# A change to a kernel

A Trainium2 kernel in raw Bass. Each change is traced through the code before it is run; then its result is given, and at the end why.

## The inputs

From the reference program:

~~~python
kernel_name = 'mk_gnn_ffn_d1_gnn_r32_88c1e4'
~~~

The reference program's inputs, by name, type and shape:

~~~text
x: float32 [3125, 256]
src: int32 [53125]
dst: int32 [53125]
L0_gnn_weight: float32 [256, 256]
L0_gnn_bias: float32 [256]
L0_ffn_U_i: float32 [256, 256]
L0_ffn_V_i: float32 [256, 256]
L0_ffn_b_i: float32 [256]
L0_ffn_U_f: float32 [256, 256]
L0_ffn_V_f: float32 [256, 256]
L0_ffn_b_f: float32 [256]
L0_ffn_U_c: float32 [256, 256]
L0_ffn_V_c: float32 [256, 256]
L0_ffn_b_c: float32 [256]
L0_ffn_U_o: float32 [256, 256]
L0_ffn_V_o: float32 [256, 256]
L0_ffn_b_o: float32 [256]
~~~

## The kernel

This version passes the check below. Parts that the changes do not touch are left out, as marked.

~~~python
from contextlib import ExitStack
import concourse.bass as bass
from concourse import mybir
F32 = mybir.dt.float32
I32 = mybir.dt.int32
U32 = mybir.dt.uint32
F16 = mybir.dt.float16
ALU = mybir.AluOpType
ACT = mybir.ActivationFunctionType
AX_X = mybir.AxisListType.X
P = 128
EPS = 1e-5
NODE_BLOCK = 125
RUN = 5
# ... lines 15 to 23 left out
def kernel_body(nc, x, src, dst, dst_src, w_gnn, b_gnn, U_i, V_i, b_i, U_c, V_c, b_c, U_o, V_o, b_o, out):
# ... lines 25 to 30 left out
    NB = NODE_BLOCK
    BLOCKS = N // NB
# ... lines 33 to 63 left out
    ORDER_S = [(FIRST_GROUP + g) % GROUPS_S for g in range(GROUPS_S)]
    ORDER = [RUN * s + r for s in ORDER_S for r in range(RUN)]
    with ExitStack() as ctx:
# ... lines 67 to 77 left out
        at = [0]
        def early(parts, n, dt=F32):
            a = gx_flat[0:parts, at[0]:at[0] + n]
            at[0] += n
# ... lines 82 to 86 left out
        assert at[0] <= RUN * MT * CHUNKS
        at[0] = RUN * MT * CHUNKS
# ... lines 89 to 92 left out
        assert at[0] <= COUNTS_AT
        W16 = early(P, DH * D, F16).rearrange("p (a d h) -> p a d h", a=2, d=DH)
        first_row = early(EDGE_ROWS, ROW_PARTS)
        before = early(EDGE_ROWS, -(-ROW_PARTS * NW // 2), F16)[:, 0:ROW_PARTS * NW].rearrange("p (q w) -> p q w", q=ROW_PARTS)
# ... lines 97 to 111 left out
        assert at[0] <= COUNTS_AT + COUNTS_LEN
# ... lines 113 to 118 left out
        at[0] = 0
        def general(n, dt=F32):
            at[0] += n
            a = h_flat[0:EDGE_ROWS, at[0] - n:at[0]]
# ... lines 123 to 158 left out
        h16 = sb("h16", [P, 2, HH, CHUNKS], F16)
# ... lines 160 to 163 left out
        rstd = sb("rstd", [NB, BLOCKS])
        var_eps = sb("var_eps", [NB, BLOCKS])
        sd = sb("sd", [NB, BLOCKS])
        newton = sb("newton", [NB, BLOCKS])
# ... lines 168 to 268 left out
        e_start = sem("e_start")
        e_seed = sem("e_seed")
        e_ps = sem("e_ps")
        e_gate = sem("e_gate")
        e_hc = sem("e_hc")
        e_ig = sem("e_ig")
        e_c = sem("e_c")
        e_tc = sem("e_tc")
        e_hi = sem("e_hi")
        e_h = sem("e_h")
        e_lo = sem("e_lo")
        g_in = sem("g_in")
        g_seq = sem("g_seq")
        g_src_copied = sem("g_src_copied")
        g_rows_ready = sem("g_rows_ready")
        g_rows_in = [[sem(f"g_rows_in{r}_{b}") for b in range(2)] for r in range(-(-BLOCKS // G_RUN))]
        g_hot_ready = sem("g_hot_ready")
        g_used = sem("g_used")
        starts_zero = sem("starts_zero")
        start_ready = sem("start_ready")
        ig_ps = [sem(f"ig_ps{i}") for i in range(2)]
        o_ps = [sem(f"o_ps{i}") for i in range(2)]
        bits_set = sem("bits_set")
        ig_seed = [sem(f"ig_seed{i}") for i in range(2)]
        o_seed = [sem(f"o_seed{i}") for i in range(2)]
        ig_gate = [sem(f"ig_gate{i}") for i in range(2)]
        o_gate = [sem(f"o_gate{i}") for i in range(2)]
        hc_ready = [sem(f"hc_ready{i}") for i in range(2)]
        ig_ready = [sem(f"ig_ready{i}") for i in range(2)]
        c_ready = [sem(f"c_ready{i}") for i in range(2)]
        tc_ready = [sem(f"tc_ready{i}") for i in range(2)]
        h_ready = [sem(f"h_ready{i}") for i in range(2)]
        hi_ready = [sem(f"hi_ready{i}") for i in range(2)]
        lo_ready = [sem(f"lo_ready{i}") for i in range(2)]
        edge_set = sem("edge_set")
        waits_passed = sem("waits_passed")
        near_ready = sem("near_ready")
        near_ps = sem("near_ps")
        far_ready = sem("far_ready")
        x1_back = sem("x1_back")
        hT_ready = sem("hT_ready")
        out_ready = sem("out_ready")
        out_done = sem("out_done")
        out_again = sem("out_again")
        DONE = 3 * STEPS - RUN * FIRST_GROUP
        LAST_ROUND = DONE - STEPS
        POST = DONE - HIDDEN
        def slot_of(t):
            return (t - 1 + RUN * FIRST_GROUP) % STEPS
        def ends_round(t):
            return slot_of(t) == STEPS - 1 and t < DONE
        def c_before(t):
            return C_START if slot_of(t) == 0 else slot_of(t) % RUN
        def c_after(t):
            return C_START if ends_round(t) else (slot_of(t) + 1) % RUN
        def at_gx(t):
            return (t - 1) % STEPS
        def h_before(t):
            return h_start[:, :, :] if slot_of(t) == 0 else h_after(t - 1)
        def h_after(t):
            if ends_round(t):
                return h_start[:, :, :]
            return h_states[:, slot_of(t), :, :]
        def cols_after(t, q):
            c0, c1 = COLS[q]
            return (c0 + 1, min(c1 + 1, CHUNKS)) if ends_round(t) else (c0, c1)
        def h_step(t):
            return h_states[:, bass.ds(t, 1), :, :].rearrange("p t m k -> p (t m) k")
        def out_parts(t, q):
            step = t - LAST_ROUND - (2 if q == 1 else 3)
            parts = [(step, 1 - q)] if step >= 0 else []
            if (t, q) == (DONE, 1):
                parts += [(STEPS - 2, 1), (STEPS - 1, 0), (STEPS - 1, 1)]
            return parts
        LAST_OUTS = (1, 1)
        OUT_ALL = [(step, d) for step in range(STEPS) for d in range(HH)]
        PRODUCTS = [(0, 0), (1, 0), (0, 1)]
        SUM_AFTER = 4
        assert FULL == HIDDEN
        FINISH_AT, NORM_AT, TURN_AT, HIGH_AT, LOW_AT = 36, 55, 53, 54, 63
# ... lines 349 to 356 stand in the diff
            if w in last:
                return BLOCKS - len(last) + last.index(w)
            if place != FINISH_AT:
                for b, later in enumerate(FIRST_LATER):
                    if w == b * BLOCKS + place + later:
                        return b
            b, rest = divmod(w - place, BLOCKS)
            first = 0 if place == FINISH_AT else len(FIRST_LATER)
            return b if rest == 0 and first <= b < BLOCKS - len(last) else None
        ROUND = 3.0 * 2.0 ** 22
        PAIRS = 11
        BATCHES = [(TB * b, TB * b + TB) for b in range(PAIRS)] + [(b, b + 1) for b in range(TB * PAIRS, BLOCKS)]
        UNITS = MT // 2
        def batch_of(b):
            return (b // TB, b % TB) if b < TB * PAIRS else (b - PAIRS * (TB - 1), 0)
        def out_group(w):
# ... lines 373 to 380 stand in the diff
                if b in last:
                    return last[b][u]
                at = FIRST_GATES + FIRST_GATES_STEP * u if b == 0 else (j1 - 1) * BLOCKS + GATES_AT + GATES_STEP * u
                return at + (1 if out else 0)
            return [(b, (j0, j1), u) for b, (j0, j1) in enumerate(BATCHES) for u in range(UNITS)
                    if w == place(b, j1, u)]
        E_SEED, E_PRODUCTS, E_GATE, E_OUT, E_OUT_GATE, E_TANH, E_CELL, E_STATE = 1, 7, 8, 13, 14, 17, 18, 25
# ... lines 388 to 402 stand in the diff
                    return t
            return 0
        def early_cols(t):
            n = CHUNKS - 1 if ends_round(t) else CHUNKS
            return slice(0, n), slice(CHUNKS - n, CHUNKS)
        def z_by_pool(j):
            return j >= 11 and j % 2 == 1
        def zs_pool(j):
            return sum(z_by_pool(u) for u in range(j + 1))
        def low_by_dve(t):
            return t >= 9 and t % 2 == 1
        def lows_dve(t):
            return sum(low_by_dve(u) for u in range(t + 1))
        def lows_act(t):
            return t + 1 - lows_dve(t)
        PLACE_KEYS, TURN_KEYS = (4, 8, 15), (6, 11, 18)
        HOTS_FROM, HOTS_LATER = 7, 3
        WARM_FIRST, WARM_EACH = 14, 1
        HOTS_AHEAD = 3
        FIRST_HOTS = OUTS + HOTS_AHEAD
        def first_hots(j):
            return range(max(0, 2 * (j - HOTS_FROM)), min(max(0, 2 * (j - HOTS_FROM + 1)), OUTS))
        def first_counts(j):
            return first_hots(j - HOTS_LATER)
        def windows_of(k):
            g, i = divmod(k, OUTS)
            return g * WINDOWS + min(HOT_WINDOWS * i, WINDOWS)
        def gates_bank(unit):
            return bank[4] if unit >= PAIRS * UNITS and unit < len(BATCHES) * UNITS and unit % 2 == 0 else bank[6]
        def tiles_of(eng, one):
            one(0, 0)
            with eng.Fori(0, (EDGE_COLS - 3) // 2) as i:
                one(i * 2 + 1, 1)
                one(i * 2 + 2, 0)
            one(EDGE_COLS - 2, 1)
            one(EDGE_COLS - 1, 0)
        uv_parts = [(n, u, w, w16) for u, (w, w16) in enumerate(((U_sb, U16), (V_sb, V16))) for n in range(3)]
        def where_far(eng, general_blocks, rounds, outputs, first=None):
            eng.wait_ge(far_ready, 1)
            with eng.If(eng.value_load(far_i[0:1, 0:1], min_val=0, max_val=1) > 0):
                if first:
                    first()
                with eng.If(eng.value_load(open_i[0:1, 0:1], min_val=0, max_val=1) > 0):
                    general_blocks()
                if rounds:
                    with eng.Fori(0, CHUNKS) as r:
                        rounds(r * STEPS + POST, r + 1)
                if outputs:
                    outputs()
        block = ctx.enter_context(nc.Block())
        @block.sync
        def _(sp):
            x_steps = x.rearrange("(c t) d -> c t d", t=STEPS)
            x1_steps = x1_dram.rearrange("(c t) d -> c t d", t=STEPS)
            out_steps = out.rearrange("(c t) d -> c t d", t=STEPS)
            dst_by_rows = dst.rearrange("(r c) -> r c", c=EDGE_COLS)
            for p0, p1 in SPLIT:
                sp.dma_start(dst_rows[p0:p1, :], dst_by_rows[p0:p1, :]).then_inc(dst_rows_in, 16)
            def load_x(c):
                js = slice(c * X_CHUNK, (c + 1) * X_CHUNK)
                for p0, p1 in SPLIT:
                    sp.dma_start(x_sb[p0:p1, js, :], x_steps[p0:p1, js, :]).then_inc(x_in[c], 16)
            load_x(0)
            load_x(1)
            sp.wait_ge(rows_known, 1)
            load_x(2)
            sp.wait_ge(win_edges_in[0], 16)
            for c in range(3, BLOCKS // X_CHUNK):
                load_x(c)
            for in_ in win_edges_in:
                sp.wait_ge(in_, 16)
            for n, (U, V, b) in enumerate(((U_i, V_i, b_i), (U_c, V_c, b_c), (U_o, V_o, b_o))):
                sp.dma_start(U_sb[:, :, n, :], U.rearrange("(a p) h -> p a h", p=P)).then_inc(weights_in, 16)
                sp.dma_start(V_sb[:, :, n, :], V.rearrange("(a p) h -> p a h", p=P)).then_inc(weights_in, 16)
                with nc.allow_non_contiguous_dma("bias columns"):
                    sp.dma_start(gb[:, n, :], b.rearrange("(a p) -> p a", p=P)).then_inc(weights_in, 16)
            sp.wait_ge(later_set, LATER)
            sp.wait_ge(line_low_act, lows_act(BLOCKS - 1))
            sp.wait_ge(line_low_dve, lows_dve(BLOCKS - 1))
            sp.dma_start(h_dram.rearrange("(j p) f -> p j f", p=NB), line).then_inc(line_stored, 16)
# ... lines 483 to 515 left out
        def _(pool):
# ... lines 517 to 566 left out
            def first_norm(j):
                pool.wait_ge(rstd_ready, 1 + [j < j1 for j0, j1 in NORMS].index(True))
                pool.wait_ge(zT_ps, j - 3)
                nc.gpsimd.tensor_scalar(z[:, j % 4, :], x_sb[:, j, :], rstd[:, j:j + 1], shift[:, j:j + 1],
# ... lines 571 to 590 left out
            def root(turn, j):
                y, t, v = rstd[:, j:j + 1], newton[:, j:j + 1], var_eps[:, j:j + 1]
# ... lines 593 to 611 left out
            for j in range(1, HIDDEN + 4):
# ... lines 613 to 617 left out
                if j - 1 < BLOCKS - 1:
                    root(j - 1, ORDER[j - 1])
# ... lines 620 to 676 left out
        def _(act):
# ... lines 678 to 681 left out
            def deviation(n):
# ... lines 683 to 685 left out
                nc.scalar.activation(sd[:, j0:j1], var_eps[:, j0:j1], ACT.Sqrt).then_inc(sqrt_ready, 1)
            def first_norm(j):
# ... lines 688 to 690 left out
                nc.scalar.activation(z[:, j % 4, :], x_sb[:, j, :], ACT.Identity, bias=shift[:, j:j + 1],
                                     scale=rstd[:, j:j + 1]).then_inc(z_ready, 1)
# ... lines 693 to 753 left out
            def gates_out(at, n):
# ... lines 755 to 758 left out
                for half in range(2):
                    m = tile % MT
                    nc.scalar.activation(
                        gx[:, at:at + n, m, :],
# ... lines 763 to 792 left out
            for w in range(PLACES_END):
# ... lines 794 to 803 left out
                t = early_turn(w, E_SEED)
                if t:
                    early_seed(t, 0, 2 * HH)
                t = early_turn(w, E_GATE)
# ... lines 808 to 810 left out
                t = early_turn(w, E_OUT_GATE)
                if t:
                    early_gate(t, 2 * HH, MT)
                t = early_turn(w, E_TANH)
# ... lines 815 to 818 left out
                t = block_at(w, HIGH_AT)
# ... lines 820 to 877 left out
            def general_block(j):
# ... lines 879 to 882 left out
                for u in range(UNITS):
                    gates_out(ORDER.index(j), 1)
# ... lines 885 to 921 left out
        def _(pe):
# ... lines 923 to 1023 left out
            def gates_x(n_blocks, buf, turned):
# ... lines 1025 to 1031 left out
                if at_unit == PAIRS * UNITS + 1:
# ... lines 1033 to 1078 left out
            for w in range(PLACES_END):
# ... lines 1080 to 1089 left out
                t = early_turn(w, E_PRODUCTS)
                if t:
                    early_products(t, 0, 2 * HH)
                if w == FULL_PARTS[E_LOW]:
                    early_low()
                t = early_turn(w, E_OUT)
# ... lines 1096 to 1115 left out
                t = block_at(w, TURN_AT)
# ... lines 1117 to 1124 left out
            def multiply(q, m0, m1, to, part, last):
                c0, c1 = COLS[q]
                n = c1 - c0
                v_part, h_part = part
# ... lines 1129 to 1135 left out
            def full_products(q, turn, hi_seen, lo_seen):
# ... lines 1137 to 1141 left out
                for part in PRODUCTS[:2]:
                    multiply(q, 0, 2 * HH, ps_g[q], part, False)
# ... lines 1144 to 1217 left out
        def _(dve):
# ... lines 1219 to 1228 left out
            def to_root(j0, j1):
                return nc.vector.tensor_scalar(var_eps[:, j0:j1], mv[:, j0:j1, 1], EPS, None, ALU.add)
# ... lines 1231 to 1260 left out
            def chunk_deviation(n):
                js = slice(*NORMS[n])
                ve, y, r = var_eps[:, js], rstd[:, js], newton[:, js]
# ... lines 1264 to 1338 left out
                    dve.wait_ge(keys_ready, k // OUTS + 1)
                if k >= RING:
                    dve.wait_ge(count_ps, windows_of(k - RING + 1))
                pairs = kp[:, k, :, :].rearrange("p a (h g) -> p (a h) g", g=2)
                of = [P, HOT_WINDOWS, P, 2]
                nc.vector.tensor_tensor(hots[:, k % RING, :, :, :, :].rearrange("p a h n g -> p (a h) n g"),
                                        iota[:, :, :].unsqueeze(1).to_broadcast(of),
                                        pairs.unsqueeze(2).to_broadcast(of), ALU.is_equal).then_inc(hot_ready, 1)
            rows_ps = bank[7][0:WIN_ROWS, 0:WIN_BATCHES]
            dve.wait_ge(w_in, 32)
            extreme(0, w_sb)
            dve.wait_ge(before_ps, 1)
            nc.vector.tensor_scalar(row_i, rows_ps, 1.0, 0.0, ALU.subtract, ALU.max).then_inc(rows_known, 1)
            counted_op(nc.vector.tensor_scalar(row_f, rows_ps, 1.0, 0.0, ALU.subtract, ALU.max))
            largest(0, 1)
            chunk_stats(0, 2)
            dve.wait_ge(consts, CONSTS)
            top(0, 1, bank[4], 1)
            chunk_stats(2, 3)
            scales(0, 1, 6, bank[4], 1)
            chunk_stats(3, 5)
            chunk_to_root(0)
            chunk_stats(5, 7)
            chunk_deviation(0)
            split_weights()
            window_starts(0)
            def zT_low(t):
                dve.wait_ge(zT_hi, t + 1)
                nc.vector.tensor_tensor(zT[:, t % 3, 1, :, :],
                                        bank[5 + t % 2][:, 0:DH * NB].rearrange("p (d n) -> p d n", d=DH),
                                        zT[:, t % 3, 0, :, :], ALU.subtract).then_inc(zT_ready, 1)
            def line_low(t):
                dve.wait_ge(line_hi, t + 1)
                nc.vector.tensor_tensor(line[:, t, 0:D], bank[t % 2][0:NB, 0:D], line[:, t, D:2 * D],
                                        ALU.subtract).then_inc(line_low_dve, 1)
            for j in range(BLOCKS + 3):
                if j < BLOCKS:
                    zT_low(j)
                if j >= 3 and low_by_dve(j - 3):
                    line_low(j - 3)
                if j == 0:
                    chunk_stats(7, 10)
                if j == 1:
                    window_starts(1)
                    chunk_to_root(1)
                if j == 2:
                    chunk_deviation(1)
                    window_starts(2)
                if j == 3:
                    chunk_stats(10, 13)
                if j in PLACE_KEYS:
                    edge_places(PLACE_KEYS.index(j))
                if j == 5:
                    chunk_stats(13, 15)
                    chunk_to_root(2)
                if j == 7:
                    chunk_deviation(2)
                if 9 <= j < 12:
                    chunk_stats(15 + 3 * (j - 9), 18 + 3 * (j - 9))
                if j == 12:
                    chunk_stats(24, 25)
                    chunk_to_root(3)
                if j == 13:
                    chunk_deviation(3)
                for k in first_hots(j):
                    one_hots(k)
            for k in range(OUTS, FIRST_HOTS):
                one_hots(k)
            def finish(j, turn):
                if turn == 0:
                    dve.wait_ge(scales_ready, 1)
                dve.wait_ge(sum_ps, turn + 1)
                number = ps_sum[turn % 2][0:NB, D:D + 1]
                link(nc.vector.tensor_scalar(inv[:, :], number, 1.0, w_scale[0:NB, 0:1], ALU.max, ALU.mult))
                link(nc.vector.reciprocal(inv[:, :], inv[:, :]))
                nc.vector.scalar_tensor_tensor(out=x_sb[:, j, :], in0=ps_sum[turn % 2][0:NB, 0:D], scalar=inv[:, 0:1],
                                               in1=x_sb[:, j, :], op0=ALU.mult, op1=ALU.add).then_inc(x1_ready, 1)
                dve.wait_ge(x1_ready, turn + 1)
                link(nc.vector.bn_stats(stats[:, j, :], x_sb[:, j, :]))
                link(nc.vector.bn_aggr(mv[:, j, :], stats[:, j, :]))
# ... lines 1419 to 1430 stand in the diff
                nc.vector.tensor_tensor(y, y, t, ALU.mult).then_inc(root_ready, 1)
            def second_norm(j, turn):
                if turn == BLOCKS - 1:
                    last_root(j)
                dve.wait_ge(root_ready, turn + 1)
                if turn >= 2:
                    dve.wait_ge(z2T_ps, turn - 1)
                nc.vector.tensor_scalar(z2[:, turn % 2, :], x_sb[:, j, :], mv[:, j, 0:1], rstd[:, j:j + 1],
                                        ALU.subtract, ALU.mult).then_inc(z2_ready, 1)
            def second_low(turn, buf, pos):
                dve.wait_ge(z2T_hi, turn + 1)
                nc.vector.tensor_tensor(z2T[:, buf, 1, :, pos, :],
                                        ps_zT[:, 0:DH * NB].rearrange("p (d n) -> p d n", d=DH),
                                        z2T[:, buf, 0, :, pos, :], ALU.subtract).then_inc(z2T_ready, 1)
            def count_covered():
                def key_test(to, value, op):
                    link(nc.vector.tensor_scalar(to.rearrange("p (k g) -> p k g", g=HOT_WINDOWS), kp[:, :, KEY, :],
                                                 value, None, op))
                key_test(inside, 0.0, ALU.is_ge)
                key_test(low_key, float(KEYS), ALU.is_lt)
                link(nc.vector.tensor_tensor(inside, inside, low_key, ALU.mult))
                nc.vector.tensor_reduce(covered[:, :], inside, AX_X, ALU.add).then_inc(covered_ready, 1)
            def uv_extreme(n, w):
                if n == 1:
                    dve.wait_ge(halved, 7)
                extreme(n, w[:, :, :, :].rearrange("p d n h -> p (d n h)"))
            weights_work = {2: lambda: uv_extreme(1, U_sb),
                            14: lambda: uv_extreme(2, V_sb),
                            15: lambda: largest(1, 3),
                            32: lambda: top(1, 3, ps_zT, 2),
                            50: lambda: scales(1, 3, 13, ps_zT, 2),
                            52: lambda: x_scales(),
                            145: count_covered}
            def early_cell(t):
                dve.wait_ge(e_gate, 2 * t - 1)
                nc.vector.scalar_tensor_tensor(out=ig_w, in0=gate_w[:, 0:HH, :], scalar=1.0,
                                               in1=gate_w[:, HH:2 * HH, :], op0=ALU.add, op1=ALU.mult
                                               ).then_inc(e_ig, 1)
                dve.wait_ge(e_hc, t)
                dve.wait_ge(e_ig, t)
                of, to = early_cols(t)
                nc.vector.scalar_tensor_tensor(out=c_st[:, c_after(t), :, to], in0=hc_w[:, :, of], scalar=0.5,
                                               in1=ig_w[:, :, of], op0=ALU.mult, op1=ALU.add).then_inc(e_c, 1)
            def early_state(t):
                dve.wait_ge(e_tc, t)
                of, to = early_cols(t)
                state = nc.vector.scalar_tensor_tensor(out=h16[:, 0, :, to], in0=gate_w[:, 2 * HH:MT, of], scalar=1.0,
                                                       in1=tc_w[:, :, of], op0=ALU.add, op1=ALU.mult)
                if not ends_round(t):
                    state.then_inc(e_hi, 1)
                    return
                state.then_inc(e_start, 1)
                nc.vector.memset(h16[:, 0, :, 0:1], 0.0).then_inc(e_start, 1)
                dve.wait_ge(e_start, 4)
                nc.vector.sem_inc(e_hi, 1)
            def early_exact(t):
                if t == HIDDEN:
                    dve.wait_ge(line_stored, 16)
                to = h_after(t) if t == HIDDEN else h_start[:, :, :]
                nc.vector.scalar_tensor_tensor(out=to, in0=gate_w[:, 2 * HH:MT, :], scalar=1.0, in1=tc_w,
                                               op0=ALU.add, op1=ALU.mult).then_inc(e_h, 1)
                if t + 1 < FULL:
                    return
                dve.wait_ge(e_hi, t)
                dve.wait_ge(e_h, t - SHARP + 2)
                nc.vector.tensor_tensor(h16[:, 1, :, :], to, h16[:, 0, :, :], ALU.subtract).then_inc(e_lo, 1)
            UV_LOW = {64: 0, 71: 1, 77: 2, 128: 3, 152: 4, 165: 5}
            for w in range(PLACES_END):
                group, pos, _ = out_group(w + WINDOWS)
                if pos == 0 and group + HOTS_AHEAD < GROUPS:
                    one_hots(group + HOTS_AHEAD)
                if w in weights_work:
                    weights_work[w]()
                b = block_at(w, FINISH_AT)
                if b is not None:
                    finish(ORDER[b], b)
                b = block_at(w, NORM_AT)
                if b is not None:
                    second_norm(ORDER[b], b)
                b = block_at(w, LOW_AT)
                if b is not None:
                    batch, at_b = batch_of(b)
                    second_low(b, batch % 2, at_b)
                if w in UV_LOW:
                    n = UV_LOW[w]
                    m, u, w_from, w16 = uv_parts[n]
                    dve.wait_ge(uv_hi, n + 1)
                    nc.vector.scalar_tensor_tensor(out=w16[:, 1, :, m * H:(m + 1) * H], in0=w_from[:, :, m, :],
                                                   scalar=w_scale[:, 1 + u:2 + u],
                                                   in1=w16[:, 0, :, m * H:(m + 1) * H], op0=ALU.mult,
                                                   op1=ALU.subtract).then_inc(uv_split, 1)
# ... lines 1522 to 1527 stand in the diff
                t = early_turn(w, E_LOW)
                if SHARP - 1 <= t < FULL:
                    early_exact(t)
                if w == FULL_PARTS[E_STATE]:
                    early_exact(FULL)
            def new_part(q, turn):
                n = COLS[q][1] - COLS[q][0]
                dve.wait_ge(hc_ready[q], turn)
                dve.wait_ge(ig_gate[q], turn)
                nc.vector.scalar_tensor_tensor(out=ig[:, q, :, 0:n], in0=gate[:, q, 0:HH, 0:n], scalar=1.0,
                                               in1=gate[:, q, HH:2 * HH, 0:n], op0=ALU.add, op1=ALU.mult
                                               ).then_inc(ig_ready[q], 1)
            def cell(q, turn, c, c0, c1):
                dve.wait_ge(ig_ready[q], turn)
                nc.vector.scalar_tensor_tensor(out=c_st[:, c, :, c0:c1], in0=hc[:, q, :, 0:c1 - c0], scalar=0.5,
                                               in1=ig[:, q, :, 0:c1 - c0], op0=ALU.mult, op1=ALU.add
                                               ).then_inc(c_ready[q], 1)
            def state(q, to, n):
                return nc.vector.scalar_tensor_tensor(out=to, in0=gate[:, q, 2 * HH:MT, 0:n], scalar=1.0,
                                                      in1=tc[:, q, :, 0:n], op0=ALU.add, op1=ALU.mult)
            def state_next(q, t):
                c0, c1 = cols_after(t, q)
                n = c1 - c0
                h = h_after(t)
                dve.wait_ge(tc_ready[q], t - HIDDEN)
                if t == DONE:
                    nc.vector.sem_inc(hi_ready[q], 1)
                    state(q, h[:, :, c0:c1], n).then_inc(h_ready[q], 1)
                    return
                if not ends_round(t):
                    state(q, h16[:, 0, :, c0:c1], n).then_inc(hi_ready[q], 1)
                    state(q, h[:, :, c0:c1], n).then_inc(h_ready[q], 1)
                    return
                dve.wait_ge(o_ps[q], t - HIDDEN)
                if q == 0:
                    counted_edge(nc.vector.memset(h16[:, 0, :, 0:1], 0.0))
                    counted_edge(state(0, h[:, :, c0:c1], n))
                    counted_edge(state(0, h16[:, 0, :, c0:c1 - 1], n - 1))
                else:
                    counted_edge(state(1, h16[:, 0, :, c0:c1], n))
                    counted_edge(nc.vector.tensor_copy(h16[:, 0, :, c0 - 1:c0], h[:, :, c0 - 1:c0]))
                dve.wait_ge(edge_set, edges_set[0])
                nc.vector.sem_inc(hi_ready[q], 1)
                if q == 0:
                    nc.vector.sem_inc(h_ready[0], 1)
                else:
                    state(1, h[:, :, c0:c1], n).then_inc(h_ready[1], 1)
            def state_low(q, t):
                c0, c1 = COLS[q]
                dve.wait_ge(h_ready[q], t - HIDDEN)
                dve.wait_ge(hi_ready[q], t - HIDDEN)
                nc.vector.tensor_tensor(h16[:, 1, :, c0:c1], h_after(t)[:, :, c0:c1], h16[:, 0, :, c0:c1],
                                        ALU.subtract).then_inc(lo_ready[q], 1)
            edges_set = [0]
            def counted_edge(ins):
                ins.then_inc(edge_set, 1)
                edges_set[0] += 1
            def cell_gap():
                for half in range(2):
                    dve.wait_ge(c_ready[half], POST)
                counted_op(nc.vector.tensor_tensor(gap[:, 1, :, :], c_st[:, c_after(DONE), :, 0:CHUNKS - 1],
                                                   c_st[:, C_START, :, 1:CHUNKS], ALU.subtract))
            outs = [0]
            def add_out(step, d):
                n = outs[0]
                outs[0] += 1
                dve.wait_ge(hT_ready, n + 1)
                cols = slice(d * P, (d + 1) * P)
                nc.vector.scalar_tensor_tensor(out=x_sb[:, step, cols], in0=ps_out[n % len(ps_out)][0:CHUNKS, 0:P],
                                               scalar=0.5, in1=x_sb[:, step, cols], op0=ALU.mult, op1=ALU.add
                                               ).then_inc(out_ready, 1)
            dve.wait_ge(sum_ps, BLOCKS)
            link(nc.vector.memset(h_start[:, :, 0:1], 0.0))
            for q in range(2):
                nc.vector.sem_inc(lo_ready[q], 1)
            for t in range(HIDDEN + 1, DONE + 1):
                n = t - HIDDEN
                def cell_after(q):
                    cell(q, n, c_after(t), *cols_after(t, q))
                if t == LAST_ROUND + 2:
# ... lines 1608 to 1737 left out
~~~

## The check

Each version is built for the chip and then run in the instruction-level simulator with its race detector on. The run must end, and the outputs must be finite and agree with the reference within bounds. A version can fail by a data race, a semaphore race, a deadlock, NaN or inf, wrong values, a read of memory that it has not written, or a refusal by the build. The simulator fills memory that was never written with NaN and refuses most reads of bytes that still belong to an earlier tile.

## Change 1, to the kernel above

~~~diff
--- before.py
+++ after.py
@@ -349,8 +349,9 @@
         GATES_AT, GATES_STEP = 62, 8
         FIRST_LATER = (5, 5, 3)
         FIRST_GATES, FIRST_GATES_STEP, FIRST_TURN_LATER = 92, 7, 3
-        LAST_AT = {FINISH_AT: (583, 605, 630), NORM_AT: (597, 616, 632), TURN_AT: (600, 618, 637),
-                   HIGH_AT: (601, 619, 638), LOW_AT: (604, 621, 640)}
+        LAST_AT = {FINISH_AT: (583, 605, 630), NORM_AT: (597, 616, 633), TURN_AT: (600, 618, 634),
+                   HIGH_AT: (601, 619, 634), LOW_AT: (604, 621, 636)}
+        LAST_ROOT_AT = 631
         PLACES_END = 650
         def block_at(w, place):
             last = LAST_AT[place]
@@ -373,8 +374,8 @@
             g, i = divmod(w, WINDOWS)
             return (g * OUTS + i // HOT_WINDOWS, i % HOT_WINDOWS,
                     i % HOT_WINDOWS == HOT_WINDOWS - 1 or i == WINDOWS - 1)
-        LAST_GATES = {PAIRS: (606, 610, 615), PAIRS + 1: (623, 626, 629), PAIRS + 2: (639, 642, 643)}
-        LAST_GATES_OUT = {PAIRS: (607, 611, 616), PAIRS + 1: (624, 627, 630), PAIRS + 2: (640, 643, 644)}
+        LAST_GATES = {PAIRS: (606, 610, 615), PAIRS + 1: (623, 626, 630), PAIRS + 2: (635, 637, 638)}
+        LAST_GATES_OUT = {PAIRS: (607, 611, 616), PAIRS + 1: (624, 628, 630), PAIRS + 2: (636, 638, 640)}
         def gates_at(w, out=False):
             last = LAST_GATES_OUT if out else LAST_GATES
             def place(b, j1, u):
@@ -388,15 +389,19 @@
         E_LOW = 26
         LAST_PARTS = {E_SEED: 0, E_PRODUCTS: 1, E_GATE: 2, E_CELL: 3, E_OUT: 4, E_OUT_GATE: 5, E_TANH: 6, E_STATE: 8,
                       E_LOW: 10}
-        LAST_TURNS = {21: 609, 22: 620, 23: 631}
-        FULL_PARTS = {E_SEED: 637, E_PRODUCTS: 638, E_LOW: 640, E_GATE: 641, E_CELL: 642, E_OUT: 643, E_OUT_GATE: 644,
-                      E_TANH: 644, E_STATE: 646}
+        LAST_TURNS = {21: 609, 22: 620, 23: 627}
+        PARTS_22 = {**LAST_PARTS, E_LOW: 9}
+        PARTS_23 = {E_SEED: 0, E_PRODUCTS: 2, E_GATE: 2, E_CELL: 4, E_OUT: 4, E_OUT_GATE: 4, E_TANH: 5, E_STATE: 5,
+                    E_LOW: 7}
+        PARTS_OF = {21: LAST_PARTS, 22: PARTS_22, 23: PARTS_23}
+        FULL_PARTS = {E_SEED: 633, E_PRODUCTS: 633, E_LOW: 635, E_GATE: 635, E_CELL: 637, E_OUT: 638, E_OUT_GATE: 640,
+                      E_TANH: 637, E_STATE: 642}
         def early_turn(w, part):
             for t in range(1, HIDDEN + 1):
                 if t == FULL:
                     at = FULL_PARTS[part]
                 else:
-                    at = LAST_TURNS[t] + LAST_PARTS[part] if t in LAST_TURNS else (t + 3) * BLOCKS + 5 + part
+                    at = LAST_TURNS[t] + PARTS_OF[t][part] if t in LAST_TURNS else (t + 3) * BLOCKS + 5 + part
                     if t == 1 and part < E_STATE:
                         at += FIRST_TURN_LATER
                 if w == at:
@@ -1419,12 +1424,14 @@
                 link(to_root(j, j + 1))
                 nc.vector.tensor_scalar(rstd[:, j:j + 1].bitcast(I32), var_eps[:, j:j + 1].bitcast(I32), -0.5,
                                         float(RSQRT_GUESS), ALU.mult, ALU.add).then_inc(guess_ready, 1)
-            def last_root(j):
+            def last_root_begun(j):
                 y, t, v = rstd[:, j:j + 1], newton[:, j:j + 1], var_eps[:, j:j + 1]
                 dve.wait_ge(guess_ready, BLOCKS)
                 for three in (3.0, 12.0):
                     link(nc.vector.tensor_scalar(t, y, v, y, ALU.mult, ALU.mult))
                     link(nc.vector.tensor_scalar(y, t, -three, y, ALU.add, ALU.mult))
+            def last_root(j):
+                y, t, v = rstd[:, j:j + 1], newton[:, j:j + 1], var_eps[:, j:j + 1]
                 link(nc.vector.tensor_scalar(t, y, v, y, ALU.mult, ALU.mult))
                 link(nc.vector.tensor_scalar(t, t, -0.5 / 4096.0, 1.5 / 16.0, ALU.mult, ALU.add))
                 dve.wait_ge(root_ready, BLOCKS - 1)
@@ -1522,6 +1529,8 @@
                 t = early_turn(w, E_CELL)
                 if t:
                     early_cell(t)
+                if w == LAST_ROOT_AT:
+                    last_root_begun(ORDER[BLOCKS - 1])
                 t = early_turn(w, E_STATE)
                 if t:
                     early_state(t)
~~~

### Trace

1. Hunks in order.
 - `LAST_AT`: the last block's places become norm 633, turn 634, high 634, low 636 (`z2`, `z2T`, `ps_zT`). `LAST_ROOT_AT = 631` is new.
 - `LAST_GATES` and `LAST_GATES_OUT`: batches 12 and 13 move (`gx`, banks 4 and 6).
 - Turn tables: turn 23 starts at 627, with `PARTS_22`, `PARTS_23` and `PARTS_OF`. `FULL_PARTS` is rewritten (`gate_w`, `tc_w`, `c_st`, `h16`, sems `e_*`).
 - `last_root` is split into `last_root_begun` and the remainder (`rstd`, `newton`, `var_eps`, `guess_ready`).
 - The DVE loop calls `last_root_begun` at w = 631.

2. Constants. `chunk_stats(24, 25)` and `j < BLOCKS` fit BLOCKS = 25. PAIRS = 11 with TB = 2 covers blocks 0 to 21, and batches 11, 12, 13 hold blocks 22, 23, 24. Turns 21, 22, 23 are in `LAST_TURNS` and FULL = HIDDEN = 24. Every `PARTS_OF[t]` has keys 21, 22, 23 and every part key, so no lookup fails. UNITS = 3 fits the three-place tuples.

3. Root split. Can the first two iterations read an unwritten guess? `finish` for block 24 runs at w = 630 and ends with `.then_inc(guess_ready, 1)`. At 631 `last_root_begun` does `dve.wait_ge(guess_ready, BLOCKS)`, the 25th increment. Its four ops are each in `link(...)`, as before. `second_norm` at 633 calls `last_root`, which redefines `y` and `t` and uses `v`, also redefined. Between them on this queue stand cell 23 (631) and state 23 (632), which touch `c_st`, `ig_w` and `h16`. Pool's `root` is limited by `j - 1 < BLOCKS - 1`, so column `ORDER[24]` is not its work. Operands are unchanged, so the split is sound.

4. Norm chain of block 24. DVE norm 633, PE turn 634, ACT high 634, DVE low 636, PE gates 635. PE's first gates unit precedes DVE's place 636 in number only, since places order one queue each. Could it cycle? DVE before 636 needs ACT high (634), which needs PE turn (634), which needs DVE 633. `early_exact(23)` at 634 waits on `e_hi` and `e_h`, which DVE raises itself. No printed edge needs PE's unit at 635 before DVE's 636.

5. Gate banks by `gates_bank`: unit 36 bank 4, 37 bank 6, 38 bank 4, 39 bank 6, 40 bank 4, 41 bank 6. Evacuation places are 624, 628, 630, 636, 638, 640. Unit 41 (PE 638) reuses bank 6 after unit 39, evacuated at 636; unit 40 (637) reuses bank 4 after 38, evacuated at 630. In both pairs the evacuation precedes the reuse in place number. The actual waits of `gates_x` are left out.

6. `gx` rows. Turn 23 seeds at 627 from `at_gx(23)` = 22, whose gates leave at 607, 611, 616. Turn 24 seeds at 633 from 23, whose gates leave at 624, 628, 630. Both are earlier on the same ACT queue; the seed's own waits are not printed.

7. Turn 23 with start 627: seed 627, products 629, gate 629, cell 631, out 631, out gate 631, tanh 632, state 632, low 634. On ACT the out gate (631) still precedes the tanh (632). Turn 22 has its exact state at 629 and cell 23 follows on DVE at 631, so the tanh of 23, which needs the cell of 23, cannot overwrite `tc_w` under `early_exact(22)`. The out gate's guard over `gate_w` is in left-out lines.

8. Turn 24: seed 633, products 633, low 635, gate 635, cell 637, tanh 637, out 638, out gate 640, state 642. For a cycle: PE `early_low` (635) stands in the code before the later left-out part of the loop; if the gates unit is in that part, low is issued first. ACT gate 635 then feeds DVE cell 637, ACT tanh 637 needs the cell, and PE out 638 and ACT out gate 640 follow. No cycle shows.

9. New order inside turn 24: tanh at 637 now comes before out gate at 640 on ACT. Before the change both were at 644, where the loop prints `E_OUT_GATE` ahead of `E_TANH`, so the gate was issued first. Does anything rely on that? `early_state(24)` on DVE at 642 begins with `dve.wait_ge(e_tc, t)` and then reads `in0=gate_w[:, 2 * HH:MT, of]` and `in1=tc_w[:, :, of]`. The writer of those `gate_w` rows is `early_gate(t, 2 * HH, MT)` on ACT at 640.

10. Semaphore values for t = 24. `early_cell` waits `e_gate` ≥ 47, met by the input and candidate gates; the output gate would bring it to 48. No printed DVE line waits for 48 before the state. `e_tc` reaches 24 with the tanh, three places before the out gate is even issued on ACT. The Trainium skill's architecture overview states that engines run their own streams and synchronise only through semaphores, so a tanh increment says nothing of a later ACT instruction.

11. Could another DVE wait between the cell (637) and the state (642) imply the out gate? At 638 to 642 there is no `finish`, norm, low, `UV_LOW` or `weights_work` entry, and `last_root_begun` is at 631. `one_hots` must be finished for the sum that `finish` consumes at 630. In `early_state` the only wait is on `e_tc`; `ends_round(24)` would add waits only after the read. So the read is unordered against the ACT write.

12. The same applies next: `early_exact(24)` at w = 642 waits `line_stored`, and reads `gate_w[:, 2 * HH:MT, :]` again before its `e_hi` and `e_h` waits. `line_stored` concerns the store of `line`, not this gate. Possible wrong data are turn 23's output gate: finite, but feeding the state at turn 24.

13. In turns 1 to 23 the out gate part (4 or 5) precedes the tanh part (5 or 6), so `e_tc` covers the gate by ACT's FIFO order. Only turn 24 breaks.

14. Weighing. The root split, bank reuse and queue order show no failure in printed lines. The output-gate read at turn 24 lost the ordering it had through the tanh increment, and no printed wait replaces it. It is present on every schedule as an unordered pair, and a stale value would be a later consequence. The forecast is a data race on `gate_w` between ACT's out gate and DVE's state of turn 24.

Verdict before the run: it fails with a data race (chance of passing: 5 in 100).

### Result

The version failed with a data race.

~~~text
RaceCondition: Single-core race (core 0)
WRITE(h16) without proper synchronization with prior op READ(h16) which is PE instruction #3067, but this WRITE is only synchronized with PE instructions through #3048.
Prior Instruction I-9722 :  PE Matmult out=[dt.float32@bank7_set+125:[[512, 128], [1, 125]]] in=[dt.float16@h16_set:[[500, 128], [1, 125]], dt.float16@V16_set+2176:[[3072, 128], [1, 128]]] start_tensor_calc=False stop_tensor_calc=False tile_size=(128, 128) tile_position=(0, 0) 
Current Instruction I-18086 : DVE TensorScalarPtr wait:S[e_tc]>=24 out=[dt.float16@h16_set:[[500, 128], [1, 250]]] in=[dt.float32@gate_set+500:[[756, 128], [1, 250]], 1, dt.float32@tc_set:[[252, 128], [1, 250]]] op0=AluOpType.add reverse0=False op1=AluOpType.mult reverse1=False apply_transpose=False is_tensor_scalar_addr=False is_scalar_tensor_tensor=True is_tensor_tensor_scan=False negate_second_output=False  update:S[e_hi]++1
~~~

## Trying a fix

Steps 9 to 11 found the lost order. The message shows its h16 side: the DVE write waits only for `e_tc` at 24, covering PE through #3048, not output product #3067. The state needs the output gate's completion; `e_gate` at 48 supplies it and keeps the early tanh.

~~~diff
--- before.py
+++ after.py
@@ -1481,4 +1481,5 @@
             def early_state(t):
                 dve.wait_ge(e_tc, t)
+                dve.wait_ge(e_gate, 2 * t)
                 of, to = early_cols(t)
                 state = nc.vector.scalar_tensor_tensor(out=h16[:, 0, :, to], in0=gate_w[:, 2 * HH:MT, of], scalar=1.0,
~~~

The output gate reads what PE's output products wrote, so its increment, likely the second per turn as `2 * t - 1` in the cell implies, orders both the `h16` reads and the `gate_w` write before the state. `early_exact` follows on the same queue. The wait closes no visible cycle, since PE 638 and ACT 640 need only earlier states. Left-out gate counts and the moved `gx` batches could still hide a second fault, a modest risk. Chance of passing: 87 in 100.

The patched version passed the check.

The run confirms that the added wait removes both unordered pairs under the simulator's check; the patched version was not run on a chip. It cures the fault and keeps every moved place, the tanh at 637 included. In turns 1 to 23 the wait adds no order.

"ACT 640 need only earlier states" is incomplete: the gate also queues behind the tanh, which needs turn 24's cell. The gate's own wait on PE was a guess at left-out lines; the passing run bears it out, since the one added wait on `e_gate` is what ordered the `h16` write after PE's output products.

## Why change 1 failed

Engines are ordered only through semaphores, as the Trainium skill's architecture overview states. Before the change the loop issued the output gate ahead of the tanh on ACT's strict FIFO queue, so the tanh's increment also vouched for the gate and, through the gate's own wait, which stands in left-out lines and which the patched run bears out, for PE's output products. A chip could overwrite `h16` under those matmuls or use a stale gate (not run).

The trace in hindsight. The forecast was right. Steps 9 and 10 decided it. The trace followed the lost order to the read of `gate_w` and missed the write of `h16` against PE's output-gate products, which the message names.

Step 3 is false in "Between them on this queue stand cell 23 (631)": at w = 631 the loop calls `early_cell` before `last_root_begun`, so only state 23 (632) of those two stands between. Step 13's part numbers hold only for turns 21 to 23: turns 1 to 20 use `E_OUT_GATE` = 14 and `E_TANH` = 17, and its conclusion that the gate comes first stands. Step 2 misstates the keys: 21, 22 and 23 are keys of `PARTS_OF`, and each `PARTS_OF[t]` holds the part keys.

The patched version keeps the root split, the moved gates and the turn places, which settles the doubts of steps 3 to 8 for the simulator. Steps 5 to 8 rested partly on left-out waits, and step 11's remark on `one_hots` was a guess.

To carry over. When a retimed schedule swaps two instructions on one engine, list every consumer that waits only on the semaphore of the one that used to come later, and check both the data it reads and the buffers it overwrites whose earlier readers were covered through the swapped instruction.
